# A change to a kernel

A Trainium2 kernel in Tile for eight cores. Each change is traced through the code before it is run; then its result is given, and at the end why.

## The inputs

From the reference program:

~~~python
kernel_name = 'mk_conv_preact_d1_conv_nchw128_9bf02f'
def setup_float32(seed: int = 0):
    np.random.seed(seed)
    _w = jnp.asarray
    def _rec_inputs():
        import jax
        import jax.numpy as jnp
        _gk = jax.random.key(0)
        x = -0.000296 + 1 * jax.random.normal(jax.random.fold_in(_gk, 1), (160, 128, 32, 32), jnp.float32)
        return x
    x = _rec_inputs()
    def _L0_conv_setup():
        import jax, jax.numpy as jnp
        import numpy as np
        N = 5
        IN_CH = 128
        OUT_CH = 128
        K = 3
        STRIDE = 1
        PAD = 1
        RES_DENOS = (3.0, 5.0)
        def _ste_floor(v):
            return v + jax.lax.stop_gradient(jnp.floor(v) - v)
        key = jax.random.key(0)
        kx, ku = jax.random.split(key)
        D = IN_CH * OUT_CH * K * K
        x = jax.random.normal(kx, (160, IN_CH, 32, 32), dtype=jnp.float32)
        U = jax.random.normal(ku, (N, D), dtype=jnp.float32) * jnp.sqrt(2.0 / D).astype(jnp.float32)
        return {'x': x, 'U': U}
    _L0_conv_all = _L0_conv_setup()
    _L0_conv_in = {k: v for k, v in _L0_conv_all.items() if k in ('U', )}
    del _L0_conv_all
    return {
        "x": x,
        "L0_conv_U": _L0_conv_in["U"],
    }
def setup_inputs():
    return {k: jnp.asarray(v).astype(jnp.bfloat16) for k, v in setup_float32(0).items()}
~~~

## The kernel

This version passes the check below.

~~~python
import concourse.bass as bass
import concourse.tile as tile
from concourse import mybir
from concourse.libnrt import get_dma_mask_from_physical, logical_to_physical_core_id, PhysicalAddress
from concourse.masks import make_identity
BF = mybir.dt.bfloat16
F32 = mybir.dt.float32
ET = mybir.EngineType
ALU = mybir.AluOpType
ACTF = mybir.ActivationFunctionType
AX = mybir.AxisListType
N_ARMS = 256
COUNTS = (4, 4, 5, 5, 5)
SLOTS = 3
MAGIC = 1.5 * 2.0**23
AHEAD = 6
def input_shard_spec():
    return {}
POS = [(s, p) for s in range(5) for p in range(COUNTS[s])]
FIRST = [sum(COUNTS[:s]) for s in range(5)]
N_POS = len(POS)
def image_of(rank, j):
    s, p = POS[j]
    shared = 7 * COUNTS[s]
    q = shared + p if rank == 0 else 7 * p + rank - 1
    if shared > 32:
        q = 7 * p + rank - (1 if p < 4 else 2)
        if rank == 0 or p == 4 and rank == 1:
            return None
    if q >= 32:
        return None
    return 5 * q + s
OWN = sum(image_of(0, j) is not None for j in range(N_POS))
MSGS = [(j, h, 2 * j + h) for j in range(4) for h in range(2)]
MSGS += [(j, None, (1, 2, 4, 6, 8, 9)[j % 6]) for j in range(4, N_POS)]
N_SEM = 10
GROUPS = (((1,), (2,), (4,), (5, 6), (3,), (7,)), ((1, 2), (4, 5, 6), (3, 7)))
N_ARRIVED = len(GROUPS[0]) + len(GROUPS[1]) * (N_SEM - 1)
def groups_of(m):
    return GROUPS[min(m, 1)]
def sem_of(r, m):
    (g,) = [i for i, rs in enumerate(groups_of(m)) if r in rs]
    if m == 0:
        return g
    return len(GROUPS[0]) + g * (N_SEM - 1) + MSGS[m][2] - 1
def kernel(tc, ins, outs):
    nc = tc.nc
    x_d = ins["x"].rearrange("b c h w -> c b (h w)")
    u_d = ins["L0_conv_U"].rearrange("n (o k) -> n o k", o=128)
    u_flat = ins["L0_conv_U"].rearrange("n k -> (n k)")
    out_d = outs[0].rearrange("b c h w -> c b (h w)")
    share = 5 * 128 * 1152 // 8
    with (
        tc.sbuf_pool(name="keep", bufs=1) as keep,
        tc.sbuf_pool(name="work", bufs=3) as work,
        tc.psum_pool(name="ps_t", bufs=3) as ps_t,
        tc.psum_pool(name="ps_c", bufs=4) as ps_c,
        tc.psum_pool(name="ps_s", bufs=1) as ps_s,
        tc.manual_schedule(engines={ET.PE, ET.Activation, ET.DVE, ET.SP, ET.Pool}),
    ):
        recv = keep.tile([128, 7, SLOTS * 2048], BF, name="recv")
        every = keep.tile([2, 8, 1], F32, name="every")
        xt = [keep.tile([128, 2048], BF, name=f"x_{i}") for i in range((N_POS + 1) // 2)]
        def part(t, j, h=None):
            at = 1024 * (j % 2)
            return t[:, at : at + 1024] if h is None else t[:, at + 512 * h : at + 512 * h + 512]
        def xs(j, h=None):
            return part(xt[j // 2], j, h)
        ut = [keep.tile([128, 1152], BF, name=f"u_{s}") for s in range(5)]
        wt = [keep.tile([128, 9, 128], BF, name=f"w_{s}") for s in range(5)]
        xp = [keep.tile([128, 34, 34], BF, name=f"xp_{i}") for i in range(4)]
        piece = keep.tile([128, share // 128], BF, name="piece")
        with tc.collective(
            replica_groups=[list(range(8))],
            shared_outs=[recv[:], every[:]],
            sems=N_ARRIVED + SLOTS + 1,
        ) as cc:
            arrived = lambda r, m: cc.sems[sem_of(r, m)]
            ack = cc.sems[N_ARRIVED : N_ARRIVED + SLOTS]
            every_sem = cc.sems[N_ARRIVED + SLOTS]
            def load(items, ranged=False, eng=nc.sync):
                for arm in tc.SwitchCoreId([eng.engine], n=N_ARMS):
                    r = arm.logical % 8
                    if ranged:
                        mine = u_flat[r * share : (r + 1) * share].rearrange("(p f) -> p f", p=128)
                        nc.sync.dma_start(out=piece[:], in_=mine)
                    for it in items:
                        if isinstance(it, tuple):
                            if r:
                                eng.dma_start(out=ut[it[1]][:], in_=u_d[it[1]])
                        elif image_of(r, it) is not None:
                            eng.dma_start(out=xs(it), in_=x_d[:, image_of(r, it), :])
            def target(it):
                return ut[it[1]][:] if isinstance(it, tuple) else xs(it)
            def gate(it):
                if it in scarce:
                    nc.vector.memset(target(it).bitcast(F32), 0.0)
                else:
                    nc.vector.memset(target(it)[:, :2], 0.0)
            load([0], ranged=True)
            nc.sync.dma_start(out=ut[0][:], in_=u_d[0])
            load([1])
            nc.sync.dma_start(out=ut[1][:], in_=u_d[1])
            warm = keep.tile([128, 512], BF, name="warm")
            nc.vector.memset(warm[:], 0.0)
            ones2 = keep.tile([2, 128], BF, name="ones2")
            nc.vector.memset(ones2[:], 1.0)
            half = keep.tile([128, 1], F32, name="half")
            nc.vector.memset(half[:], -0.5 + 2.0**-20)
            eps = keep.tile([128, 1], F32, name="eps")
            nc.vector.memset(eps[:], 1e-5)
            gmask = keep.tile([128, 128], F32, name="gmask")
            nc.vector.memset(gmask[:], 0.25)
            for t in xp:
                nc.vector.memset(t[:, 0:34:33, :], 0.0)
                nc.vector.memset(t[:, :, 0:34:33], 0.0)
            ident = keep.tile([128, 128], BF, name="ident")
            make_identity(nc, ident[:])
            ident15 = keep.tile([128, 128], BF, name="ident15")
            nc.vector.tensor_scalar(out=ident15[:], in0=ident[:], scalar1=15.0, scalar2=None, op0=ALU.mult)
            g3 = gmask[:].rearrange("p (g k) -> p g k", k=4)
            nc.gpsimd.affine_select(
                out=g3, in_=g3, pattern=[[-4, 32], [0, 4]], compare_op=ALU.is_ge,
                fill=0.0, base=0, channel_multiplier=1,
            )
            nc.gpsimd.affine_select(
                out=g3, in_=g3, pattern=[[4, 32], [0, 4]], compare_op=ALU.is_ge,
                fill=0.0, base=3, channel_multiplier=-1,
            )
            folds = [keep.tile([128, 360], BF, name=f"fold_{i}") for i in range(2)]
            part_mask = {}
            for n in (384, 512):
                part_mask[n] = keep.tile([128, 128], F32, name=f"gmask_{n}")
                nc.gpsimd.tensor_scalar(
                    out=part_mask[n][:], in0=gmask[:], scalar1=n / 1024, scalar2=0.0, op0=ALU.mult, op1=ALU.add
                )
            nc.gpsimd.memset(ut[2][:].bitcast(F32), 0.0)
            root = keep.tile([128, 1], F32, name="root")
            nc.scalar.activation(out=root[:], in_=eps[:], func=ACTF.Sqrt)
            def warm_up(n):
                for _ in range(n):
                    pd = ps_c.tile([128, 512], F32, name="ps")
                    nc.tensor.matmul(pd[:], lhsT=warm[:, :128], rhs=warm[:], start=True, stop=True)
            u3 = [u[:].rearrange("p (i t) -> p i t", t=9) for u in ut]
            turned, scaled = {}, {}
            def w_turn(s, c):
                pw = ps_t.tile([128, 3, 128], F32, name="pw")
                for t in range(3):
                    nc.tensor.matmul(pw[:, t, :], lhsT=u3[s][:, :, 3 * c + t], rhs=ident15[:], start=True, stop=True)
                turned[s, c] = pw
            def w_scale(s, a, b, on_dve=False):
                tf = work.tile([128, b - a, 128], F32, name="tf")
                src = turned[s, a // 3][:, a % 3 : a % 3 + b - a, :]
                if on_dve:
                    nc.vector.tensor_scalar(
                        out=tf[:], in0=src, scalar1=inv[:], scalar2=half[:], op0=ALU.mult, op1=ALU.add
                    )
                else:
                    nc.scalar.activation(out=tf[:], in_=src, func=ACTF.Identity, bias=half[:], scale=inv[:])
                scaled[s, a] = tf
            def w_round(s, a, b):
                first = max(k for t, k in scaled if t == s and k <= a)
                tf = scaled[s, first]
                nc.vector.tensor_scalar(
                    out=wt[s][:, a:b, :], in0=tf[:, a - first : b - first, :], scalar1=MAGIC, scalar2=-MAGIC, op0=ALU.add, op1=ALU.add
                )
            def bn(j, mv, i):
                st = work.tile([128, 2, 6], F32, name="st")
                for h in range(2):
                    nc.vector.bn_stats(out=st[:, h, :], in_=xs(j, h))
                nc.vector.bn_aggr(out=mv[:, i, :], in_=st[:])
                nc.vector.scalar_tensor_tensor(
                    out=mv[:, i, 1:2], in0=mv[:, i, 0:1], scalar=mv[:, i, 0:1], in1=mv[:, i, 1:2],
                    op0=ALU.mult, op1=ALU.add,
                )
            def spread(mv, n):
                pg = ps_s.tile([128, n, 2], F32, name="pt")
                nc.tensor.matmul(pg[:], lhsT=gmask[:], rhs=mv[:], start=True, stop=True)
                return pg
            junk = keep.tile([128, 1024], BF, name="junk")
            def sums(src, mv, i):
                n = src.shape[1]
                for k, func, scale in ((0, ACTF.Identity, 1.0 / 1024), (1, ACTF.Square, 1.0 / 32)):
                    nc.scalar.activation(
                        out=junk[:, :n], in_=src, func=func, scale=scale, accum_out=mv[:, i, k : k + 1]
                    )
            def group_mean(pg, n):
                gm = work.tile([128, n, 2], F32, name="gm")
                nc.vector.tensor_copy(out=gm[:], in_=pg[:])
                return gm
            def deviation(gm, n):
                var = work.tile([128, n], F32, name="var")
                for i in range(n):
                    nc.vector.scalar_tensor_tensor(
                        out=var[:, i : i + 1], in0=gm[:, i, 0:1], scalar=gm[:, i, 0:1], in1=gm[:, i, 1:2],
                        op0=ALU.mult, op1=ALU.subtract,
                    )
                nc.vector.tensor_scalar(
                    out=var[:], in0=var[:], scalar1=0.0, scalar2=-1.0, op0=ALU.min, op1=ALU.mult
                )
                std = work.tile([128, n], F32, name="std")
                nc.scalar.activation(out=std[:], in_=var[:], func=ACTF.Sqrt, bias=eps[:])
                return gm, std
            def scale_bias(gm, std, n):
                rstd = work.tile([128, n], F32, name="rstd")
                nc.vector.reciprocal(out=rstd[:], in_=std[:])
                nb = work.tile([128, n], F32, name="nb")
                nc.vector.scalar_tensor_tensor(
                    out=nb[:], in0=gm[:, :, 0], scalar=-1.0, in1=rstd[:], op0=ALU.mult, op1=ALU.mult
                )
                return [(rstd[:, i : i + 1], nb[:, i : i + 1]) for i in range(n)]
            def normalise(j, ab):
                nc.scalar.activation(
                    out=xp[j % len(xp)][:, 1:33, 1:33], in_=xs(j).rearrange("p (h w) -> p h w", w=32),
                    func=ACTF.Identity, bias=ab[1], scale=ab[0],
                )
            warm_up(8)
            mm = keep.tile([128, 2], BF, name="mm")
            for i, op in enumerate((ALU.max, ALU.min)):
                nc.vector.tensor_tensor(out=folds[i][:], in0=piece[:, :360], in1=piece[:, 360:], op=op)
            for i, op in enumerate((ALU.max, ALU.min)):
                nc.vector.tensor_reduce(out=mm[:, i : i + 1], in_=folds[i][:], axis=AX.X, op=op, negate=i == 1)
            nc.gpsimd.tensor_copy(out=xs(2)[:, :1], in_=mm[:, 1:2])
            def bn_part(j, src):
                st = keep.tile([128, 6], F32, name=f"st{j}")
                nc.vector.bn_stats(out=st[:], in_=src)
                return st
            st0 = bn_part(0, xs(0)[:, 640:])
            pt = ps_c.tile([2, 128], F32, name="ps")
            nc.tensor.matmul(pt[:], lhsT=mm[:], rhs=ident[:], start=True, stop=True)
            rm = keep.tile([2, 1], F32, name="rm")
            nc.vector.tensor_reduce(out=rm[:], in_=pt[:], axis=AX.X, op=ALU.max)
            cc.remote_dma_broadcast_einops(every[:], rm[:], remote_sem=every_sem, repeat="R p f -> S p R f")
            cc.wait_inc(every_sem, 16, acquire=[every[:]])
            scarce = [j for j in range(N_POS) if any(image_of(r, j) is None for r in range(8))] + [("u", 3), ("u", 4)]
            def clear(n):
                for _ in range(n):
                    nc.gpsimd.memset(target(scarce.pop(0)).bitcast(F32), 0.0)
            load(range(2, 6))
            load([6, 7], eng=nc.gpsimd)
            def bn_moments(st, j):
                mv = keep.tile([128, 1, 2], F32, name=f"mv{j}")
                nc.vector.bn_aggr(out=mv[:, 0, :], in_=st[:])
                nc.vector.scalar_tensor_tensor(
                    out=mv[:, 0, 1:2], in0=mv[:, 0, 0:1], scalar=mv[:, 0, 0:1], in1=mv[:, 0, 1:2],
                    op0=ALU.mult, op1=ALU.add,
                )
                return mv
            def spread_parts(act, dve, n):
                pg = ps_s.tile([128, 1, 2], F32, name="pt")
                nc.tensor.matmul(pg[:], lhsT=gmask[:], rhs=act[:], start=True, stop=False)
                nc.tensor.matmul(pg[:], lhsT=part_mask[n][:], rhs=dve[:], start=False, stop=True)
                return pg
            def square_up(src, mv, i, ks):
                n = src.shape[1]
                for k in ks:
                    nc.scalar.activation(
                        out=junk[:, :n], in_=src, func=(ACTF.Identity, ACTF.Square)[k], scale=(1.0 / 1024, 1.0 / 32)[k],
                        accum_out=mv[:, i, k : k + 1],
                    )
            act0 = keep.tile([128, 1, 2], F32, name="act0")
            act1 = keep.tile([128, 1, 2], F32, name="act1")
            def rows(j, a, b):
                return (
                    xp[j % len(xp)][:, 1 + a : 1 + b, 1:33],
                    xs(j)[:, 32 * a : 32 * b].rearrange("p (h w) -> p h w", w=32),
                )
            def act_rows(j, a, b, scale, bias):
                dst, src = rows(j, a, b)
                nc.scalar.activation(out=dst, in_=src, func=ACTF.Identity, bias=bias, scale=scale)
            square_up(xs(0)[:, :640], act0, 0, (0, 1))
            square_up(xs(1, 1), act1, 0, (0, 1))
            dve0 = bn_moments(st0, 0)
            st1 = bn_part(1, xs(1, 0))
            for c in range(2):
                w_turn(0, c)
            pg0 = spread_parts(act0, dve0, 384)
            w_turn(0, 2)
            warm_up(1)
            mean0 = keep.tile([128, 1], F32, name="mean0")
            nc.vector.tensor_copy(out=mean0[:], in_=pg0[:, 0, 0:1])
            top = keep.tile([2, 1], BF, name="top")
            nc.vector.tensor_reduce(out=top[:], in_=every[:].rearrange("p r f -> p (r f)"), axis=AX.X, op=ALU.max)
            pr = ps_c.tile([128, 1], F32, name="ps")
            nc.tensor.matmul(pr[:], lhsT=ones2[:], rhs=top[:], start=True, stop=True)
            warm_up(2)
            dve1 = keep.tile([128, 1, 2], F32, name="dve1")
            nc.vector.bn_aggr(out=dve1[:, 0, :], in_=st1[:])
            msq0 = keep.tile([128, 1], F32, name="msq0")
            nc.vector.scalar_tensor_tensor(
                out=msq0[:], in0=mean0[:], scalar=mean0[:], in1=eps[:], op0=ALU.mult, op1=ALU.subtract
            )
            nc.vector.scalar_tensor_tensor(
                out=dve1[:, 0, 1:2], in0=dve1[:, 0, 0:1], scalar=dve1[:, 0, 0:1], in1=dve1[:, 0, 1:2],
                op0=ALU.mult, op1=ALU.add,
            )
            var0 = keep.tile([128, 1], F32, name="var0")
            nc.vector.scalar_tensor_tensor(
                out=var0[:], in0=pg0[:, 0, 1:2], scalar=msq0[:], in1=eps[:], op0=ALU.subtract, op1=ALU.max
            )
            std0 = keep.tile([128, 1], F32, name="std0")
            nc.scalar.activation(out=std0[:], in_=var0[:], func=ACTF.Sqrt)
            inv = keep.tile([128, 1], F32, name="inv")
            nc.vector.reciprocal(out=inv[:], in_=pr[:])
            for c in range(3):
                w_scale(0, 3 * c, 3 * c + 3)
            pg1 = spread_parts(act1, dve1, 512)
            warm_up(3)
            rstd0 = keep.tile([128, 1], F32, name="rstd0")
            nc.vector.reciprocal(out=rstd0[:], in_=std0[:])
            def dve_rows(a, b):
                dst, src = rows(0, a, b)
                nc.vector.tensor_scalar(
                    out=dst, in0=src, scalar1=mean0[:], scalar2=rstd0[:], op0=ALU.subtract, op1=ALU.mult
                )
            dve_rows(0, 13)
            w_round(0, 0, 1)
            w_round(0, 1, 3)
            w_round(0, 3, 6)
            gm1 = group_mean(pg1, 1)
            nb0 = keep.tile([128, 1], F32, name="nb0")
            nc.vector.scalar_tensor_tensor(
                out=nb0[:], in0=mean0[:], scalar=-1.0, in1=rstd0[:], op0=ALU.mult, op1=ALU.mult
            )
            act_rows(0, 13, 32, rstd0[:], nb0[:])
            w_round(0, 6, 9)
            box = {1: deviation(gm1, 1)}
            s2 = keep.tile([128, 1], F32, name="s2")
            nc.vector.tensor_scalar(out=s2[:], in0=pr[:], scalar1=1.0 / 15.0, scalar2=None, op0=ALU.mult)
            clear(8)
            norm = {}
            before = [[] for _ in range(2 * N_POS)]
            amid = [[] for _ in range(2 * N_POS)]
            after = [[] for _ in range(2 * N_POS)]
            def at(where, k, f, *a, **kw):
                where[k].append(lambda: f(*a, **kw))
            def measure(js):
                mv = box[js[0]] = work.tile([128, len(js), 2], F32, name="mv")
                bn(js[0], mv, 0)
                if len(js) > 1:
                    sums(xs(js[1]), mv, 1)
            def finish(js):
                box[js[0]] = deviation(group_mean(spread(box[js[0]], len(js)), len(js)), len(js))
            def settle(js):
                for j, ab in zip(js, scale_bias(*box[js[0]], len(js))):
                    norm[j] = ab
            def norm_late(j):
                normalise(j, norm[j])
            def measure_act(j):
                box[j] = work.tile([128, 1, 2], F32, name="mv")
                sums(xs(j), box[j], 0)
            def settle_1():
                ((scale, bias),) = scale_bias(*box[1], 1)
                act_rows(1, 0, 17, scale, bias)
                act_rows(1, 17, 32, scale, bias)
            at(before, 1, settle_1)
            at(before, 1, measure, [2])
            at(before, 1, measure_act, 3)
            for j in (2, 3):
                at(amid, j, finish, [j])
                at(before, j + 1, settle, [j])
                at(before, j + 1, norm_late, j)
            for j in range(4, N_POS, 2):
                js = [i for i in (j, j + 1) if i < N_POS]
                at(before, 2 * j - 5, measure, js)
                at(amid, 2 * j - 3, finish, js)
                at(before, 2 * j - 2, settle, js)
                at(before, 2 * j - 2, norm_late, j)
                if len(js) > 1:
                    at(before, 2 * j - 1, norm_late, j + 1)
            for s in range(1, 5):
                for c in range(3):
                    k = 2 * FIRST[s] - 6 + c
                    at(before, k, w_turn, s, c)
                    at(before, k, w_scale, s, 3 * c, 3 * c + 3)
                    at(before, k + 1, w_round, s, 3 * c, 3 * c + 3)
            early, late = [("u", 2), 8, 9, 10, 11, 12], [13, ("u", 3), 14, 15, 16, 17, 18, ("u", 4), 19, 20, 21, 22]
            for i, it in enumerate(early):
                at(after, i, gate, it)
            at(before, 8, load, early)
            for i, it in enumerate(late):
                at(after, 5 + i, gate, it)
            at(before, 18, load, late)
            def parts_of(j, h):
                return [(0, 12), (12, 16)] if j == h == 0 else [(0, 16)]
            def sent(r, j, h):
                if h is None:
                    return [(0, 32)]
                return parts_of(j, h) if r == 1 else [(0, 16)]
            for j in range(N_POS):
                s, _ = POS[j]
                pad = xp[j % len(xp)]
                for h in range(2):
                    for f in before[2 * j + h]:
                        f()
                    for a, b in parts_of(j, h):
                        ps = ps_c.tile([128, 512], F32, name="ps")[:, : 32 * (b - a)]
                        for t in range(9):
                            if t == 5 and a == 0:
                                for f in amid[2 * j + h]:
                                    f()
                            dy, dx = divmod(t, 3)
                            nc.tensor.matmul(
                                ps.rearrange("p (h w) -> p h w", w=32), lhsT=wt[s][:, t, :],
                                rhs=pad[:, 16 * h + a + dy : 16 * h + b + dy, dx : dx + 32],
                                start=t == 0, stop=t == 8,
                            )
                        x = xs(j, h)[:, 32 * a : 32 * b]
                        nc.vector.scalar_tensor_tensor(
                            out=x, in0=ps, scalar=s2[:], in1=x, op0=ALU.mult, op1=ALU.add
                        )
                    for f in after[2 * j + h]:
                        f()
            def columns(j, h, base=0):
                at = base + 1024 * (j % 2)
                return slice(at, at + 1024) if h is None else slice(at + 512 * h, at + 512 * h + 512)
            def slot(j):
                return j // 2 % SLOTS * 2048
            def step(v):
                return v[1] - v[0] if len(v) > 1 else 1
            def bank(j):
                return j // 2
            for arm in tc.SwitchCoreId([ET.Pool, ET.SP], n=N_ARMS):
                me = arm.logical % 8
                chip = arm.logical - me
                phys = lambda rank: PhysicalAddress.from_phys(
                    logical_to_physical_core_id(chip + rank, arm.node_id_4), node_id=arm.node_id_4
                )
                if me:
                    to = phys(0)
                    mask = get_dma_mask_from_physical(arm.pa.phys, to.phys)
                    owned = SLOTS - 1
                    for m, (j, h, _) in enumerate(MSGS):
                        if image_of(me, j) is None:
                            continue
                        if bank(j) > owned:
                            owned = bank(j)
                            cc.wait_inc(ack[owned % SLOTS], 1, block_collective=True)
                        whole = columns(j, h)
                        for a, b in sent(me, j, h):
                            at = whole.start + 32 * a
                            cols = slice(at, at + 32 * (b - a))
                            cc.remote_dma(
                                recv[:, me - 1, slot(j) + cols.start : slot(j) + cols.stop], xt[j // 2][:, cols],
                                remote_sem=arrived(me, m), pid=to.pnc, routing_id=to.rid, dma_engine_mask=mask,
                            )
                else:
                    cc.wait_entry_barrier(synchronizes=[recv[:]])
                    for m, (j, h, _) in enumerate(MSGS):
                        rows = slice(0, 1024) if h is None else slice(512 * h, 512 * h + 512)
                        if image_of(0, j) is not None:
                            nc.sync.dma_start(out=out_d[:, image_of(0, j), rows], in_=xs(j, h))
                        for g in groups_of(m):
                            rs = [r for r in g if image_of(r, j) is not None]
                            if rs:
                                cols = columns(j, h, slot(j))
                                mine = recv[:, rs[0] - 1 : rs[-1] : step(rs), cols]
                                count = sum(
                                    get_dma_mask_from_physical(phys(r).phys, arm.pa.phys).bit_count()
                                    * len(sent(r, j, h))
                                    for r in rs
                                )
                                cc.wait_inc(
                                    arrived(rs[0], m), count, acquire=[recv[:, r - 1, cols] for r in rs]
                                )
                                bs = [image_of(r, j) for r in rs]
                                nc.sync.dma_start(
                                    out=out_d[:, bs[0] : bs[-1] + 1 : step(bs), rows], in_=mine
                                )
                            if j % 2 == 0 or h == 0:
                                continue
                            for r in g:
                                if all(image_of(r, i) is None for i in range(N_POS) if bank(i) == bank(j) + SLOTS):
                                    continue
                                back = get_dma_mask_from_physical(arm.pa.phys, phys(r).phys)
                                at = slot(j)
                                cc.remote_sem_update(
                                    ack[bank(j) % SLOTS], pid=phys(r).pnc, routing_id=phys(r).rid,
                                    dma_engine_mask=back & -back, release=[recv[:, r - 1, at : at + 2048]],
                                )
~~~

## The check

Each version is built for the chip and then run in the instruction-level simulator with its race detector on. The run must end, and the outputs must be finite and agree with the reference within bounds. A version can fail by a data race, a semaphore race, a deadlock, NaN or inf, wrong values, a read of memory that it has not written, or a refusal by the build. The simulator fills memory that was never written with NaN and refuses most reads of bytes that still belong to an earlier tile. Tile gives a tile its slot at its first write; tiles of one tag take their slots in the order in which the code first writes them, while other ready work may be reordered; a deadlock over slots is found when the kernel is built. The race detector takes semaphore waits and drains, with what follows from them, as order. Queue order serves between TensorE's matmuls and transposes, except in the row-tile case below; on another engine it does not order a compute instruction's write after an earlier compute instruction's read, whatever the distance. It also counts as data races, when nothing orders them, two engines on one PSUM bank and 32-partition quadrant, reads included; two matmuls from different row tiles of one tiling mode into one bank and quadrant; and two Pool instructions in which different Q7 cores both read or both write the same 16 partitions, the cores being counted from each operand's start partition. A wait on an engine's compute instruction covers its earlier compute instructions. Most reads of SBUF or PSUM bytes last written under another tensor's name are refused, padding included.

## Change 1, to the kernel above

~~~diff
--- before.py
+++ after.py
@@ -78,9 +78,11 @@
             arrived = lambda r, m: cc.sems[sem_of(r, m)]
             ack = cc.sems[N_ARRIVED : N_ARRIVED + SLOTS]
             every_sem = cc.sems[N_ARRIVED + SLOTS]
-            def load(items, ranged=False, eng=nc.sync):
+            def load(items, ranged=False, eng=nc.sync, ranks=range(8)):
                 for arm in tc.SwitchCoreId([eng.engine], n=N_ARMS):
                     r = arm.logical % 8
+                    if r not in ranks:
+                        continue
                     if ranged:
                         mine = u_flat[r * share : (r + 1) * share].rearrange("(p f) -> p f", p=128)
                         nc.sync.dma_start(out=piece[:], in_=mine)
@@ -88,7 +90,7 @@
                         if isinstance(it, tuple):
                             if r:
                                 eng.dma_start(out=ut[it[1]][:], in_=u_d[it[1]])
-                        elif image_of(r, it) is not None:
+                        elif image_of(r, it) is not None and (r or it < 6 or eng is nc.gpsimd):
                             eng.dma_start(out=xs(it), in_=x_d[:, image_of(r, it), :])
             def target(it):
                 return ut[it[1]][:] if isinstance(it, tuple) else xs(it)
@@ -127,13 +129,10 @@
                 out=g3, in_=g3, pattern=[[4, 32], [0, 4]], compare_op=ALU.is_ge,
                 fill=0.0, base=3, channel_multiplier=-1,
             )
-            folds = [keep.tile([128, 360], BF, name=f"fold_{i}") for i in range(2)]
-            part_mask = {}
-            for n in (384, 512):
-                part_mask[n] = keep.tile([128, 128], F32, name=f"gmask_{n}")
-                nc.gpsimd.tensor_scalar(
-                    out=part_mask[n][:], in0=gmask[:], scalar1=n / 1024, scalar2=0.0, op0=ALU.mult, op1=ALU.add
-                )
+            gmean = keep.tile([128, 128], BF, name="gmean")
+            nc.gpsimd.tensor_scalar(
+                out=gmean[:], in0=gmask[:], scalar1=1.0 / 1024, scalar2=0.0, op0=ALU.mult, op1=ALU.add
+            )
             nc.gpsimd.memset(ut[2][:].bitcast(F32), 0.0)
             root = keep.tile([128, 1], F32, name="root")
             nc.scalar.activation(out=root[:], in_=eps[:], func=ACTF.Sqrt)
@@ -214,20 +213,60 @@
                     out=xp[j % len(xp)][:, 1:33, 1:33], in_=xs(j).rearrange("p (h w) -> p h w", w=32),
                     func=ACTF.Identity, bias=ab[1], scale=ab[0],
                 )
-            warm_up(8)
+            warm_up(6)
             mm = keep.tile([128, 2], BF, name="mm")
+            folds = [[keep.tile([128, n], BF, name=f"fold_{i}_{n}") for n in (360, 180)] for i in range(2)]
             for i, op in enumerate((ALU.max, ALU.min)):
-                nc.vector.tensor_tensor(out=folds[i][:], in0=piece[:, :360], in1=piece[:, 360:], op=op)
+                nc.vector.tensor_tensor(out=folds[i][0][:], in0=piece[:, :360], in1=piece[:, 360:], op=op)
             for i, op in enumerate((ALU.max, ALU.min)):
-                nc.vector.tensor_reduce(out=mm[:, i : i + 1], in_=folds[i][:], axis=AX.X, op=op, negate=i == 1)
+                wide, narrow = folds[i]
+                nc.vector.tensor_tensor(out=narrow[:], in0=wide[:, :180], in1=wide[:, 180:], op=op)
+            for i, op in enumerate((ALU.max, ALU.min)):
+                nc.vector.tensor_reduce(out=mm[:, i : i + 1], in_=folds[i][1][:], axis=AX.X, op=op, negate=i == 1)
             nc.gpsimd.tensor_copy(out=xs(2)[:, :1], in_=mm[:, 1:2])
-            def bn_part(j, src):
-                st = keep.tile([128, 6], F32, name=f"st{j}")
-                nc.vector.bn_stats(out=st[:], in_=src)
-                return st
-            st0 = bn_part(0, xs(0)[:, 640:])
+            def fold(pm, j, ks):
+                for k in ks:
+                    nc.tensor.matmul(
+                        pm[:], lhsT=gmean[:], rhs=xs(j)[:, 128 * k : 128 * k + 128], start=k == 0, stop=k == 7
+                    )
+            def squares(src, name):
+                e2 = keep.tile([128, 1], F32, name=name)
+                n = src.shape[1]
+                nc.scalar.activation(out=junk[:, :n], in_=src, func=ACTF.Square, scale=1.0 / 32, accum_out=e2[:])
+                return e2
+            def spread_to(pg, e2s):
+                for i, e2 in enumerate(e2s):
+                    nc.tensor.matmul(pg[:], lhsT=gmask[:], rhs=e2[:], start=i == 0, stop=i == len(e2s) - 1)
+            def column(name):
+                return keep.tile([128, 1], F32, name=name)
+            def mean_of(pm, name):
+                mean, msq = column(name), column(name + "_sq")
+                nc.vector.tensor_reduce(out=mean[:], in_=pm[:], axis=AX.X, op=ALU.add)
+                nc.vector.scalar_tensor_tensor(
+                    out=msq[:], in0=mean[:], scalar=mean[:], in1=eps[:], op0=ALU.mult, op1=ALU.subtract
+                )
+                return mean, msq
+            def std_of(pg, msq, name):
+                var, std = column(name + "_var"), column(name)
+                nc.vector.scalar_tensor_tensor(
+                    out=var[:], in0=pg[:], scalar=msq[:], in1=eps[:], op0=ALU.subtract, op1=ALU.max
+                )
+                nc.scalar.activation(out=std[:], in_=var[:], func=ACTF.Sqrt)
+                return std
+            def rows(j, a, b):
+                return (
+                    xp[j % len(xp)][:, 1 + a : 1 + b, 1:33],
+                    xs(j)[:, 32 * a : 32 * b].rearrange("p (h w) -> p h w", w=32),
+                )
+            def act_rows(j, a, b, scale, bias):
+                dst, src = rows(j, a, b)
+                nc.scalar.activation(out=dst, in_=src, func=ACTF.Identity, bias=bias, scale=scale)
+            e0 = squares(xs(0), "e0")
+            pm0 = ps_c.tile([128, 128], F32, name="ps")
+            fold(pm0, 0, range(5))
             pt = ps_c.tile([2, 128], F32, name="ps")
             nc.tensor.matmul(pt[:], lhsT=mm[:], rhs=ident[:], start=True, stop=True)
+            fold(pm0, 0, range(5, 8))
             rm = keep.tile([2, 1], F32, name="rm")
             nc.vector.tensor_reduce(out=rm[:], in_=pt[:], axis=AX.X, op=ALU.max)
             cc.remote_dma_broadcast_einops(every[:], rm[:], remote_sem=every_sem, repeat="R p f -> S p R f")
@@ -236,78 +275,30 @@
             def clear(n):
                 for _ in range(n):
                     nc.gpsimd.memset(target(scarce.pop(0)).bitcast(F32), 0.0)
-            load(range(2, 6))
-            load([6, 7], eng=nc.gpsimd)
-            def bn_moments(st, j):
-                mv = keep.tile([128, 1, 2], F32, name=f"mv{j}")
-                nc.vector.bn_aggr(out=mv[:, 0, :], in_=st[:])
-                nc.vector.scalar_tensor_tensor(
-                    out=mv[:, 0, 1:2], in0=mv[:, 0, 0:1], scalar=mv[:, 0, 0:1], in1=mv[:, 0, 1:2],
-                    op0=ALU.mult, op1=ALU.add,
-                )
-                return mv
-            def spread_parts(act, dve, n):
-                pg = ps_s.tile([128, 1, 2], F32, name="pt")
-                nc.tensor.matmul(pg[:], lhsT=gmask[:], rhs=act[:], start=True, stop=False)
-                nc.tensor.matmul(pg[:], lhsT=part_mask[n][:], rhs=dve[:], start=False, stop=True)
-                return pg
-            def square_up(src, mv, i, ks):
-                n = src.shape[1]
-                for k in ks:
-                    nc.scalar.activation(
-                        out=junk[:, :n], in_=src, func=(ACTF.Identity, ACTF.Square)[k], scale=(1.0 / 1024, 1.0 / 32)[k],
-                        accum_out=mv[:, i, k : k + 1],
-                    )
-            act0 = keep.tile([128, 1, 2], F32, name="act0")
-            act1 = keep.tile([128, 1, 2], F32, name="act1")
-            def rows(j, a, b):
-                return (
-                    xp[j % len(xp)][:, 1 + a : 1 + b, 1:33],
-                    xs(j)[:, 32 * a : 32 * b].rearrange("p (h w) -> p h w", w=32),
-                )
-            def act_rows(j, a, b, scale, bias):
-                dst, src = rows(j, a, b)
-                nc.scalar.activation(out=dst, in_=src, func=ACTF.Identity, bias=bias, scale=scale)
-            square_up(xs(0)[:, :640], act0, 0, (0, 1))
-            square_up(xs(1, 1), act1, 0, (0, 1))
-            dve0 = bn_moments(st0, 0)
-            st1 = bn_part(1, xs(1, 0))
-            for c in range(2):
-                w_turn(0, c)
-            pg0 = spread_parts(act0, dve0, 384)
+            load(range(2, 4))
+            load([4, 5], eng=nc.gpsimd)
+            load([6, 7], eng=nc.gpsimd, ranks=[0])
+            w_turn(0, 0)
+            pg0 = ps_s.tile([128, 1], F32, name="pt")
+            spread_to(pg0, [e0])
+            mean0, msq0 = mean_of(pm0, "mean0")
+            std0 = std_of(pg0, msq0, "std0")
+            w_turn(0, 1)
             w_turn(0, 2)
-            warm_up(1)
-            mean0 = keep.tile([128, 1], F32, name="mean0")
-            nc.vector.tensor_copy(out=mean0[:], in_=pg0[:, 0, 0:1])
+            pm1 = ps_c.tile([128, 128], F32, name="ps")
+            fold(pm1, 1, range(8))
+            e1 = [squares(xs(1, 0), "e1_0")]
             top = keep.tile([2, 1], BF, name="top")
             nc.vector.tensor_reduce(out=top[:], in_=every[:].rearrange("p r f -> p (r f)"), axis=AX.X, op=ALU.max)
             pr = ps_c.tile([128, 1], F32, name="ps")
             nc.tensor.matmul(pr[:], lhsT=ones2[:], rhs=top[:], start=True, stop=True)
             warm_up(2)
-            dve1 = keep.tile([128, 1, 2], F32, name="dve1")
-            nc.vector.bn_aggr(out=dve1[:, 0, :], in_=st1[:])
-            msq0 = keep.tile([128, 1], F32, name="msq0")
-            nc.vector.scalar_tensor_tensor(
-                out=msq0[:], in0=mean0[:], scalar=mean0[:], in1=eps[:], op0=ALU.mult, op1=ALU.subtract
-            )
-            nc.vector.scalar_tensor_tensor(
-                out=dve1[:, 0, 1:2], in0=dve1[:, 0, 0:1], scalar=dve1[:, 0, 0:1], in1=dve1[:, 0, 1:2],
-                op0=ALU.mult, op1=ALU.add,
-            )
-            var0 = keep.tile([128, 1], F32, name="var0")
-            nc.vector.scalar_tensor_tensor(
-                out=var0[:], in0=pg0[:, 0, 1:2], scalar=msq0[:], in1=eps[:], op0=ALU.subtract, op1=ALU.max
-            )
-            std0 = keep.tile([128, 1], F32, name="std0")
-            nc.scalar.activation(out=std0[:], in_=var0[:], func=ACTF.Sqrt)
-            inv = keep.tile([128, 1], F32, name="inv")
+            rstd0 = column("rstd0")
+            nc.vector.reciprocal(out=rstd0[:], in_=std0[:])
+            inv = column("inv")
             nc.vector.reciprocal(out=inv[:], in_=pr[:])
-            for c in range(3):
-                w_scale(0, 3 * c, 3 * c + 3)
-            pg1 = spread_parts(act1, dve1, 512)
-            warm_up(3)
-            rstd0 = keep.tile([128, 1], F32, name="rstd0")
-            nc.vector.reciprocal(out=rstd0[:], in_=std0[:])
+            for a, b in ((0, 1), (1, 3), (3, 6), (6, 7)):
+                w_scale(0, a, b)
             def dve_rows(a, b):
                 dst, src = rows(0, a, b)
                 nc.vector.tensor_scalar(
@@ -315,19 +306,22 @@
                 )
             dve_rows(0, 13)
             w_round(0, 0, 1)
+            w_scale(0, 7, 9, on_dve=True)
             w_round(0, 1, 3)
-            w_round(0, 3, 6)
-            gm1 = group_mean(pg1, 1)
-            nb0 = keep.tile([128, 1], F32, name="nb0")
+            w_round(0, 7, 9)
+            nb0 = column("nb0")
             nc.vector.scalar_tensor_tensor(
                 out=nb0[:], in0=mean0[:], scalar=-1.0, in1=rstd0[:], op0=ALU.mult, op1=ALU.mult
             )
+            w_round(0, 3, 6)
+            w_round(0, 6, 7)
             act_rows(0, 13, 32, rstd0[:], nb0[:])
-            w_round(0, 6, 9)
-            box = {1: deviation(gm1, 1)}
-            s2 = keep.tile([128, 1], F32, name="s2")
+            e1.append(squares(xs(1, 1), "e1_1"))
+            mean1, msq1 = mean_of(pm1, "mean1")
+            s2 = column("s2")
             nc.vector.tensor_scalar(out=s2[:], in0=pr[:], scalar1=1.0 / 15.0, scalar2=None, op0=ALU.mult)
-            clear(8)
+            clear(4)
+            box = {}
             norm = {}
             before = [[] for _ in range(2 * N_POS)]
             amid = [[] for _ in range(2 * N_POS)]
@@ -350,9 +344,16 @@
                 box[j] = work.tile([128, 1, 2], F32, name="mv")
                 sums(xs(j), box[j], 0)
             def settle_1():
-                ((scale, bias),) = scale_bias(*box[1], 1)
-                act_rows(1, 0, 17, scale, bias)
-                act_rows(1, 17, 32, scale, bias)
+                pg1 = ps_s.tile([128, 1], F32, name="pt")
+                spread_to(pg1, e1)
+                std1 = std_of(pg1, msq1, "std1")
+                rstd1, nb1 = column("rstd1"), column("nb1")
+                nc.vector.reciprocal(out=rstd1[:], in_=std1[:])
+                nc.vector.scalar_tensor_tensor(
+                    out=nb1[:], in0=mean1[:], scalar=-1.0, in1=rstd1[:], op0=ALU.mult, op1=ALU.mult
+                )
+                act_rows(1, 0, 17, rstd1[:], nb1[:])
+                act_rows(1, 17, 32, rstd1[:], nb1[:])
             at(before, 1, settle_1)
             at(before, 1, measure, [2])
             at(before, 1, measure_act, 3)
@@ -374,9 +375,10 @@
                     at(before, k, w_turn, s, c)
                     at(before, k, w_scale, s, 3 * c, 3 * c + 3)
                     at(before, k + 1, w_round, s, 3 * c, 3 * c + 3)
-            early, late = [("u", 2), 8, 9, 10, 11, 12], [13, ("u", 3), 14, 15, 16, 17, 18, ("u", 4), 19, 20, 21, 22]
+            early, late = [("u", 2), 6, 7, 8, 9, 10, 11, 12], [13, ("u", 3), 14, 15, 16, 17, 18, ("u", 4), 19, 20, 21, 22]
             for i, it in enumerate(early):
-                at(after, i, gate, it)
+                if it not in (6, 7):
+                    at(after, max(i - 2, 0), gate, it)
             at(before, 8, load, early)
             for i, it in enumerate(late):
                 at(after, 5 + i, gate, it)
@@ -395,15 +397,16 @@
                         f()
                     for a, b in parts_of(j, h):
                         ps = ps_c.tile([128, 512], F32, name="ps")[:, : 32 * (b - a)]
-                        for t in range(9):
-                            if t == 5 and a == 0:
+                        taps = (0, 1, 2, 7, 8, 3, 4, 5, 6) if j == h == 0 else range(9)
+                        for i, t in enumerate(taps):
+                            if i == 5 and a == 0:
                                 for f in amid[2 * j + h]:
                                     f()
                             dy, dx = divmod(t, 3)
                             nc.tensor.matmul(
                                 ps.rearrange("p (h w) -> p h w", w=32), lhsT=wt[s][:, t, :],
                                 rhs=pad[:, 16 * h + a + dy : 16 * h + b + dy, dx : dx + 32],
-                                start=t == 0, stop=t == 8,
+                                start=i == 0, stop=i == 8,
                             )
                         x = xs(j, h)[:, 32 * a : 32 * b]
                         nc.vector.scalar_tensor_tensor(
~~~

### Trace

1. The hunks in order:
 - `load`: gains `ranks` with a `continue`, and rank 0 skips items of 6 or more unless the queue is Pool.
 - Masks: `part_mask` goes. `gmean` [128,128] bf16 is added.
 - Folds: tiles of 360 and 180. New helpers `fold`, `squares`, `spread_to`, `mean_of`, `std_of`. `pm0` takes tag "ps" (4 bufs).
 - Prologue: loads 2..3 on SP, 4..5 on Pool, 6..7 on Pool for rank 0 only. `pg0` takes tag "pt", `pm1` and `pr` take "ps". `w_scale` splits s=0 into (0,1), (1,3), (3,6), (6,7), all tag "tf" in `work` (3 bufs).
 - DVE order: `w_scale(0, 7, 9, on_dve=True)` goes between rounds. `clear(8)` becomes `clear(4)`.
 - `settle_1`: new statistics for image 1.
 - `early` gains 6 and 7, without gates.
 - Convolution: tap order 0,1,2,7,8,3,4,5,6 for j = h = 0.

2. Does rank 0 lose an image through `(r or it < 6 or eng is nc.gpsimd)`? COUNTS give shared = 28, 28, 35, 35, 35. For s = 0 and 1, rank 0 has q = 28..31, so j = 0..7 exist. For s ≥ 2, shared > 32 returns None. Rank 0 therefore needs 0..7 only: 0 to 5 pass `it < 6`, and 6 and 7 come through Pool. Nothing is lost.

3. Does `clear(4)` leave a tile unwritten? `scarce` is 8..22 plus u3 and u4. The four cleared are 8..11. `gate` tests `it in scarce` when it runs, so 12 and later get the full DVE memset. Gate positions: `max(i - 2, 0)` gives ("u",2) → 0, 8 (i=3) → 1, 12 (i=7) → 5, as before. This closes.

4. Operands of the folds: `rhs=xs(j)[:, 128 * k : 128 * k + 128]` with bf16 `gmean`, output [128,128] fp32, 512 bytes per partition, one bank. `gmean` holds 0.25/1024 = 2^-12, exact in bf16. `start=k == 0, stop=k == 7` spans both `fold(pm0, ...)` calls, with the `pt` matmul between them. `pt` is another "ps" tile and so another bank; its `first_mm` clears only its own bank, which is how the Trainium skill's PSUM page describes the zero region. The sum over 128 columns of `pm0` gives the group mean. `e0` is the sum of (x/32)², that is E[x²], and `gmask` averages it. var = E[x²] − (mean² − eps), floored at eps. The arithmetic is sound, and each DVE instruction here takes at most one PSUM tensor input.

5. Tag "ps": six warm-ups, then pm0 (7th), pt (8), pm1 (9), pr (10), two warm-ups (11, 12), convolution (13 on). With four slots, the warm-ups 11 and 12 have the slots of pm0, whose reader in `mean_of(pm0, ...)` stands earlier, and of pt, read by `rm`, to take; nothing reads the warm-ups, so the convolution can follow them; pm1 is read before the loop, and so is pr, whose last reader is `s2`. "pt" has one slot: pg0 is read by `std_of` before pg1 is written in `settle_1`. No cycle here.

6. Tag "tf": `tf = work.tile([128, b - a, 128], F32, name="tf")` with `tc.sbuf_pool(name="work", bufs=3)`. Tiles of one tag share three slots whatever their shape. First writes for s = 0, in code order:
 - A = (0,1), B = (1,3), C = (3,6), D = (6,7) on ScalarE
 - E = (7,9) on DVE

 A, B, C fill the three slots. D needs A's slot, which is freed after `w_round(0, 0, 1)` on DVE. That round follows `dve_rows(0, 13)`, which needs `rstd0`. `std0` is ahead of D on ScalarE, so ScalarE merely waits and D gets in.

7. What does E wait for? DVE is written as `dve_rows(0, 13)`, `w_round(0, 0, 1)`, `w_scale(0, 7, 9, on_dve=True)`, `w_round(0, 1, 3)`, `w_round(0, 7, 9)`, `w_round(0, 3, 6)`, `w_round(0, 6, 7)`. When E is to be written, the slots hold D (in A's place), B and C. B is freed by `w_round(0, 1, 3)`, C by `w_round(0, 3, 6)`, D by `w_round(0, 6, 7)`. All three stand behind E on the same DVE queue. Could D be passed over to give E A's slot? First writes of a tag go in code order, so D precedes E; and if E did take it, D on ScalarE would simply follow later, but that is not the order.

8. Could DVE run `w_round(0, 1, 3)` first? Its input B is ready, and a free scheduler might move it ahead. The kernel, however, opens `tc.manual_schedule(engines={ET.PE, ET.Activation, ET.DVE, ET.SP, ET.Pool})`, which names DVE; read as keeping the written order, DVE stands at E for a slot that only its own later instruction frees. That is a cycle of one engine, found at the build. The before version wrote only three "tf" tiles for s = 0, so it never met this. The one uncertainty is how strictly that context keeps order.

9. Rounding lookups: `w_round(0, 7, 9)` takes first = max(k ≤ 7) = 7; (6,7) takes 6; (3,6) takes 3. `turned[0, 2][:, 1:3]` serves (7,9). The indices are right, and the new taps cover all nine with `start=i == 0, stop=i == 8`.

10. Who writes xs(6) and xs(7) on ranks 1 to 7? `load([6, 7], eng=nc.gpsimd, ranks=[0])` skips them. Their load is in `early`, issued by `at(before, 8, load, early)`. For j = 6 the loop sets `at(before, 2 * j - 5, measure, js)`, which is before[7]. before[7] runs at j = 3, h = 1; before[8] at j = 4, h = 0. So `bn` reads xs(6) and `sums` reads xs(7) one trip before their load is issued. There is no gate or clear for 6 and 7. image_of(1, 6) has q = 14, so rank 1 does use it.

11. The consequence on those ranks: bn_stats reads bytes nobody wrote, which the simulator holds as NaN. The check counts that among its failures, as a read of memory that it has not written. A reordering within an engine does not help, since the read precedes the write in the traced program and the load waits behind the read.

12. Remaining places: xs(2)[:, :1] is still written by Pool before load 2, which is a pre-existing gate. `settle_1` reads `e1`, with both halves written by ScalarE before the loop. `mean1` and `msq1` are written before the loop. These close.

13. Ranking: step 10 is certain on any schedule, but it needs the kernel to run. Step 7 stops the build earlier if DVE keeps its written order, which manual scheduling of that engine indicates. The version should fail, most likely by a slot deadlock on "tf" at the build, with the read of unwritten xs(6) and xs(7) on ranks 1 to 7 next should it get built.

Verdict before the run: it deadlocks (chance of passing: 3 in 100).

### Result

The version deadlocked.

~~~text
concourse.bass_interp.DeadlockException: Deadlock detected!
Tile tf_2135 (needed by I-2136, InstTensorScalarPtr from kernel.py::154) is waiting for a slot of tag 'tf' (without tag= or offset=, a tile's tag is its name) of pool 'work' (bufs=3); all of that tag's slots are held by tf_2127, tf_2129, tf_2131.
If the tiles on a line above must be live at the same time, raise bufs= for their tag or give some of them another tag.
Core 0, ins I-2137, InstTensorScalarPtr from kernel.py::163 deadlocked waiting for instruction I-2136, InstTensorScalarPtr from kernel.py::154 to start in instruction I-2137
Core 0, ins I-2138, InstTensorScalarPtr from kernel.py::163 deadlocked waiting for instruction I-2136, InstTensorScalarPtr from kernel.py::154 to complete in instruction I-2138
Core 0, ins I-2138, InstTensorScalarPtr from kernel.py::163 deadlocked waiting for instruction I-2137, InstTensorScalarPtr from kernel.py::163 to start in instruction I-2138
Core 0, ins I-2140, InstTensorScalarPtr from kernel.py::313 deadlocked waiting for instruction I-2138, InstTensorScalarPtr from kernel.py::163 to start in instruction I-2140
Core 0, ins I-2141, InstTensorScalarPtr from kernel.py::163 deadlocked waiting for instruction I-2140, InstTensorScalarPtr from kernel.py::313 to start in instruction I-2141
Core 0, ins I-2142, InstTensorScalarPtr from kernel.py::163 deadlocked waiting for instruction I-2141, InstTensorScalarPtr from kernel.py::163 to start in instruction I-2142
Core 0, ins I-2143, InstActivation from kernel.py::263 deadlocked waiting for instruction I-2140, InstTensorScalarPtr from kernel.py::313 to complete in instruction I-2143
Core 0, ins I-2145, InstActivation from kernel.py::235 deadlocked waiting for instruction I-2143, InstActivation from kernel.py::263 to start in instruction I-2145
Core 0, ins I-2148, InstTensorReduce from kernel.py::244 deadlocked waiting for instruction I-2142, InstTensorScalarPtr from kernel.py::163 to start in instruction I-2148
[cut]
~~~

## Trying a fix

Step 7 found it: tf_2135 is its E, needed by I-2136; tf_2127, tf_2129 and tf_2131 are B, C and D, and I-2137, the round that frees B, stands behind I-2136. The round must go first. Step 10's late load of images 6 and 7 needs mending too.

~~~diff
--- before.py
+++ after.py
@@ -307,6 +307,6 @@
             dve_rows(0, 13)
             w_round(0, 0, 1)
+            w_round(0, 1, 3)
             w_scale(0, 7, 9, on_dve=True)
-            w_round(0, 1, 3)
             w_round(0, 7, 9)
             nb0 = column("nb0")
@@ -380,5 +380,5 @@
                 if it not in (6, 7):
                     at(after, max(i - 2, 0), gate, it)
-            at(before, 8, load, early)
+            at(before, 6, load, early)
             for i, it in enumerate(late):
                 at(after, 5 + i, gate, it)
~~~

`w_round(0, 1, 3)` frees B, so E can take that slot while C and D stay live. `before[6]` comes after the last early gate in `after[5]` and before `measure` in `before[7]`, so ranks 1 to 7 load images 6 and 7 first. No space is added. The remaining risk is rank 0, whose Pool load of those images lies in another switch, and a fault in the new statistics that the deadlock hid. Chance of passing: 82 in 100.

The patched version passed the check.

The patched version passes, so the two edits together are enough; it was not run on a chip. No run tried either edit alone, and none printed the unwritten read, so the need for the load's move rests on the code. The patch cures the fault. The (7,9) scaling on DVE now follows a round that reads ScalarE's (1,3) tile. Another place to mend is the shared name "tf" in `w_scale`.

## Why change 1 failed

The deciding rule is that tiles of one tag share its `bufs` slots whatever their shape, and that a slot comes back only after its tile's last use. It comes from the code and the message. On an engine whose written order is kept, a write must not stand ahead of all the readers that could free a slot for it. In the earlier kernel s = 0 made three "tf" tiles, which fitted the three slots.

For the load, a read placed in the code before the only write of its bytes finds them unwritten. The earlier kernel loaded images 6 and 7 in its prologue.

On a chip. The build stops while the instructions are being ordered, so no program exists and nothing reaches a chip.

The trace in hindsight. Steps 6 and 7 decided it, and both hold. Step 8 left open how strictly manual scheduling keeps DVE order; the result settles that it kept it here.

Step 10 named a second fault in the code. The patched version moves that load to before[6] and passes. The unwritten read that step 11 foresaw was not seen in a run, since no run had the slot fault mended and the load left where it was.

To carry over. When a change splits a tile into more pieces under one tag, count the pieces against `bufs`, and check that the readers that could free a slot are not all queued behind the new write on the same in-order engine.
